# A change to a kernel

A Trainium2 kernel in raw Bass. Each change is traced through the code before it is run; then its result is given, and at the end why.

## The kernel

This version passes the check below. Parts that the changes do not touch are left out, as marked.

~~~python
import concourse.bass as bass
from concourse import mybir
from contextlib import ExitStack
F32 = mybir.dt.float32
F32R = mybir.dt.float32r
F16 = mybir.dt.float16
I32 = mybir.dt.int32
U32 = mybir.dt.uint32
U16 = mybir.dt.uint16
ALU = mybir.AluOpType
ACT = mybir.ActivationFunctionType
AX = mybir.AxisListType
EPS = 1e-5
ROUND = 12582912.0
RSQRT_MAGIC = 1597463007
class Steps:
    def __init__(self, engine, semaphore):
        self.engine, self.semaphore, self.count, self.turns = engine, semaphore, 0, None
    def did(self, instruction):
        instruction.then_inc(self.semaphore, 1)
        self.count += 1
    def join(self):
        self.engine.wait_ge(self.semaphore, self.count if self.turns is None else self.turns + self.count)
    def enter(self, index, first, per_turn):
        self.turns, self.start, self.per_turn = (index - first) * per_turn, self.count, per_turn
    def leave(self, trips):
        assert self.count - self.start == self.per_turn, (self.count, self.start)
        self.turns, self.count = None, self.start + self.per_turn * trips
def gps_layer(nc, x, src, dst, edge_weight1, mW1, mb1, ln_g, ln_b, mW2, mb2, uW1, ub1, uW2, ub2,
              Wqkv, Wout, bout, gamma, beta, Wr, br, W1, b1, W2, b2, out):
    N, D = x.shape
    E = src.shape[0]
    NP = 125
    NB = N // NP
    EC = E // NP
    KD = D // 128
    G = 2
    UE = 128 * G
    TURN = 10
    UNITS = -(-((E + NB * (UE - 1)) // UE) // TURN) * TURN
    TILES = UNITS * G
    SC = 20
    HD = 64
    NQ = Wqkv.shape[0] // 3
    HEADS = NQ // HD
    QC = NQ // 128
    NE, _, HID = W1.shape
    HC = HID // 128
    TOPK = 2
    SLOT_TILES = (TOPK * N + NE * 127) // 128
    KT = TOPK * NB
    HR = NP + 2
    assert NP * NB == N and NP * EC == E and SLOT_TILES % 2 == 0 and D == 256
    dst_table = nc.dram_tensor("dst_table", [N, D], F32).ap()
    sorted_edges = nc.dram_tensor("sorted_edges", [128 * TILES, 4], F32).ap()
    expert_in = nc.dram_tensor("expert_in", [SLOT_TILES * 128, D], F32).ap()
    expert_out = nc.dram_tensor("expert_out", [SLOT_TILES * 128, D], F32).ap()
    ctx = ExitStack()
    with ctx:
        def sem(name):
            return ctx.enter_context(nc.semaphore(name))
        base = (nc.sbuf_base + 31) // 32 * 32
        place, size_of, filled, cursor = {}, {}, {}, [base]
        def region(name, size):
            place[name], size_of[name], filled[name] = cursor[0], size, 0
            cursor[0] += (size + 31) // 32 * 32
        def at(name, shape, dt, owner, byte=0):
            return nc.alloc_sbuf_tensor_at(name, shape, dt, offset=place[owner] + byte)
        def nbytes(shape, dt):
            n = {F16: 2, U16: 2}.get(dt, 4)
            for k in shape[1:]:
                n *= k
            return (n + 31) // 32 * 32
        def inside(name, shape, dt, owner):
            t = at(name, shape, dt, owner, filled[owner])
            filled[owner] += nbytes(shape, dt)
            assert filled[owner] <= size_of[owner], (owner, name, filled[owner])
            return t
        NODE = NB * D * 4
        region("res", NODE)
        region("blocks", NODE)
        assert KD * 128 == D
        region("turned", NODE)
        region("src_hi", NODE)
        region("src_lo", NODE)
        region("edges", TILES * 16 + 512)
        region("work", 34 * 1024)
        region("weights", 32 * 1024)
        region("small", 9600)
        ctx.enter_context(nc.sbuf_tensor("arena", [128, (cursor[0] - base) // 4], F32))
# ... lines 91 to 93 left out
        xnT = at("xnT_t", [128, NB, KD, 128], F32, "turned")
        src_hi = at("src_hi_t", [128, NB, D], F32R, "src_hi")
        src_lo = at("src_lo_t", [128, NB, D], F32R, "src_lo")
        recs = at("recs_t", [128, TILES, 4], F32, "edges")
        rec_sb = at("rec_sb_t", [128, EC, 4], F32, "edges")
        place_u = at("place_u_t", [128, EC], U16, "edges", EC * 16)
        assert 128 * TILES < 65536
        onehot = at("onehot_t", [128, NB, EC], F16, "turned")
        masked = at("masked_t", [128, NB, EC], U16, "turned")
        scanned = at("scanned_t", [128, NB * EC], F16, "work")
        src_i = at("src_i_t", [128, EC], I32, "blocks")
        dst_i = at("dst_i_t", [128, EC], I32, "blocks", 2048)
        blk_f = at("blk_f_t", [128, EC], F32, "blocks", 4096)
        row_f = at("row_f_t", [128, EC], F32, "blocks", 6144)
        rank_f = at("rank_f_t", [128, EC], F32, "blocks", 8192)
        pos_i = at("pos_i_t", [128, EC], I32, "blocks", 10240)
        blk_h = at("blk_h_t", [128, EC], F16, "blocks", 22528)
        low_i = at("low_i_t", [128, EC], I32, "blocks", 12288)
        top_i = at("top_i_t", [128, EC], I32, "blocks", 14336)
        d2_r = at("d2_r_t", [128, EC], F32R, "blocks", 16384)
        d2_f = at("d2_f_t", [128, EC], F32, "blocks", 18432)
        unit_le = at("unit_le_t", [1, UNITS, NB], F16, "work")
        defaults = at("defaults_t", [128, TILES // 10, 4], F32, "blocks", 23552)
        bias_bc = at("bias_bc_t", [128, D], F32, "work", 32768)
        bout_bc = at("bout_bc_t", [128, D], F32, "work", 33792)
# ... lines 119 to 129 left out
        SPLIT = (KD * G - 1) * 128
# ... lines 131 to 137 left out
        x2T = [at(f"x2T{i}", [128, KD, NP], F32, "work", NODE + 1024 * i) for i in range(2)]
        assert 8192 + 4096 * 2 <= NODE
        w1_sb = at("w1_sb_t", [128, NE, KD, HID], F32, "src_hi")
        b1_bc = at("b1_bc_t", [128, NE, HID], F32, "src_hi", 32768)
# ... lines 142 to 171 left out
        iota = s("iota", [128, 256])
        earlier = s("earlier", [128, 128])
        ones = s("ones", [128, 128])
# ... lines 175 to 188 left out
        stats = s("stats", [128, NB, 6])
        meanvar = s("meanvar", [128, NB, 2])
        rstd = s("rstd", [128, NB])
        rowcnt = s("rowcnt", [128, NB])
        cum = s("cum", [128, NB])
        ints = at("ints", [128, NB], I32, "blocks", 24704)
        prefix = s("prefix", [128, NB])
# ... lines 196 to 204 left out
        scat_idx = s("scat_idx", [128, 2, SC], I32)
# ... lines 206 to 239 left out
        scat_rec = inside("scat_rec", [128, 2, SC, 4], F32, "small")
        ps = ctx.enter_context(nc.psum_tensor("ps", [128, 8, 512], F32))
        def bank(b, n=512, rows=128, first=0):
            return ps[0:rows, b, first:first + n]
        edges_in, x_in, mw1_in, bw_in = sem("edges_in"), sem("x_in"), sem("mw1_in"), sem("bw_in")
        wmix_in, small_in, upd_w_in, uw1_in = sem("wmix_in"), sem("small_in"), sem("upd_w_in"), sem("uw1_in")
        defaults_out, zeros_out, recs_in = sem("defaults_out"), sem("zeros_out"), sem("recs_in")
        consts, fills, ident_ok = sem("consts"), sem("fills"), sem("ident_ok")
        dve_step, act_step, pool_step = sem("dve_step"), sem("act_step"), sem("pool_step")
        wT_ps, wT_sb = sem("wT_ps"), sem("wT_sb")
        rowcnt_ok, counts_ps, pos_ok, units_ok = sem("rowcnt_ok"), sem("counts_ps"), sem("pos_ok"), sem("units_ok")
        scattered = [sem(f"scattered{h}") for h in range(2)]
# ... lines 252 to 274 left out
        slot_out = [sem(f"slot_out{k}") for k in range(2)]
        sxT_ps, sxT_sb, sh_ps, sh_pre, sh_sb, shT_ps, shT_lead, shT_sb, sy_ps, sy_sb = (sem(n) for n in (
            "sxT_ps", "sxT_sb", "sh_ps", "sh_pre", "sh_sb", "shT_ps", "shT_lead", "shT_sb", "sy_ps", "sy_sb"))
        pick_in = [sem(f"pick_in{k}") for k in range(4)]
        w2_lead_ok, w2_rest_ok = sem("w2_lead_ok"), sem("w2_rest_ok")
        picked, final_ok, stored = sem("picked"), sem("final_ok"), sem("stored")
        N_CONST, N_FILL = 4, 2
        N_DST = [(NB + 1) // 2, NB // 2]
        SMALL = 9
        CH = [list(range(t, min(t + 4, NB))) for t in range(0, NB, 4)]
        LAST = UNITS + 9
        def here(m, count):
            return not isinstance(m, int) or 0 <= m < count
        def steps(engine, body, first, last, trips_lo, trips_hi, turn):
            for n in range(first, turn * trips_lo):
                body(n, n % turn)
            with engine.Fori(trips_lo, trips_hi) as i:
                for k in range(turn):
                    body(turn * i + k, k)
            for n in range(turn * trips_hi, last):
                body(n, n % turn)
        def after(engine, semaphore, count):
            if not isinstance(count, int) or count > 0:
                engine.wait_ge(semaphore, count)
        def registers(engine, table, first, count, largest):
            _, values = nc.values_load_multi_w_load_instructions(
                table[0:1, bass.ds(first, count)], engines=[engine], min_val=0, max_val=largest,
                skip_runtime_bounds_check_because="the table is written with a minimum against its largest index")
            return values
        def load_blocks(engine, blk, first, k, count):
            if isinstance(first, int):
                skip = max(0, -first)
                first, k, count = first + skip, k + skip, min(count - skip, UNITS - first - skip)
                if count <= 0:
                    return
            blk.update(zip(range(k, k + count), registers(engine, unit_blk, first, count, NB - 1)))
        def load_experts(engine, ex, n, k):
            if k == 0:
                for name, first in (("wide", n), ("late", n - 2)):
                    if isinstance(n, int):
                        low, high = max(first, 0), min(first + 4, SLOT_TILES)
                    else:
                        low, high = first, first + 4
                    if isinstance(n, int) and high <= low:
                        continue
                    count = high - low if isinstance(n, int) else 4
                    skip = low - first if isinstance(n, int) else 0
                    for j, v in enumerate(registers(engine, tile_e, low, count, NE - 1)):
                        ex[name, skip + j] = v
        block = ctx.enter_context(nc.Block())
        @block.sync
        def _(sp):
            sp.dma_start(src_i[0:NP, :], src.rearrange("(p c) -> p c", p=NP)).then_inc(edges_in, 16)
            sp.dma_start(dst_i[0:NP, :], dst.rearrange("(p c) -> p c", p=NP)).then_inc(edges_in, 16)
            sp.dma_start(d2_f[0:NP, :], edge_weight1.rearrange("(p c) a -> p (c a)", p=NP)).then_inc(edges_in, 16)
            sp.dma_start(wkv_nat[:], Wqkv[NQ:3 * NQ, :].rearrange("(q p) c -> p q c", p=128)).then_inc(wmix_in, 16)
            sp.dma_start(wout_nat[:], Wout.rearrange("(o p) f -> p o f", p=128)).then_inc(wmix_in, 16)
            sp.dma_start(wq_nat[:], Wqkv[0:NQ, :].rearrange("(q p) c -> p q c", p=128)).then_inc(wmix_in, 16)
            sp.dma_start(res[0:NP], x.rearrange("(p t) d -> p t d", p=NP)).then_inc(x_in, 16)
            for k in range(KD):
                sp.dma_start(mw1_sb[:, k], mW1[0:2 * D, :].rearrange("(a k p) n -> k p a n", a=2, p=128)[k])\
                  .then_inc(mw1_in, 16)
            sp.dma_start(bw[0:1, :], mb1.rearrange("(a n) -> a n", a=1)).then_inc(bw_in, 16)
            sp.dma_start(bw[1:2, :], mW1[2 * D:2 * D + 1, :]).then_inc(bw_in, 16)
            sp.dma_start(w2c_raw[:], mW2.rearrange("(k p) n -> p k n", p=128)).then_inc(small_in, 16)
            with nc.allow_non_contiguous_dma("vectors of 256 values, one value a partition"):
                for t, v in ((g_col, ln_g), (b_col, ln_b), (ub1_col, ub1), (gamma_col, gamma), (beta_col, beta)):
                    sp.dma_start(t[:], v.rearrange("(k p) -> p k", p=128)).then_inc(small_in, 16)
                sp.dma_start(mb2_bc[:], mb2.partition_broadcast(128)).then_inc(small_in, 16)
                sp.dma_start(wr_sb[:], Wr.rearrange("(k p) e -> p k e", p=128)).then_inc(small_in, 16)
                sp.dma_start(br_bc[:], br.partition_broadcast(128)).then_inc(small_in, 16)
            sp.dma_start(bias_bc[:], ub2.partition_broadcast(128)).then_inc(upd_w_in, 16)
            sp.dma_start(bout_bc[:], bout.partition_broadcast(128)).then_inc(upd_w_in, 16)
            sp.dma_start(uw2_sb[:], uW2.rearrange("(k p) n -> p k n", p=128)).then_inc(upd_w_in, 16)
            sp.wait_ge(fills, N_FILL)
            reps = 10
            sp.dma_start(sorted_edges.rearrange("(p a b) f -> p a (b f)", p=128, a=reps),
                         defaults[:].rearrange("p b f -> p (b f)").unsqueeze(1)
                         .broadcast_to([128, reps, TILES // 10 * 4])).then_inc(defaults_out, 16)
            reps = SLOT_TILES * D // 2048
            sp.dma_start(expert_in.rearrange("(p s) d -> p (s d)", p=128).rearrange("p (a b) -> p a b", a=reps),
                         zero_rows[:].unsqueeze(1).broadcast_to([128, reps, 2048])).then_inc(zeros_out, 16)
            for t in range(NB):
                sp.wait_ge(dst_sb, t + 1)
                sp.dma_start(dst_table.rearrange("(p t) d -> p t d", p=NP)[:, t, :], dst_stage[t % 2][0:NP, :])\
                  .then_inc(dst_out[t % 2], 16)
            sp.wait_ge(mixG_sb, KD)
            sp.dma_start(uw1_sb[:], uW1.rearrange("(k p) n -> p k n", p=128)).then_inc(uw1_in, 16)
            for h in range(2):
                sp.wait_ge(scattered[h], 16 * EC // 2)
            sp.dma_start(recs[:], sorted_edges.rearrange("(p t) f -> p t f", p=128)).then_inc(recs_in, 16)
            sp.wait_ge(pre_ps, UNITS)
            for e in range(NE):
                sp.dma_start(w1_sb[:, e], W1[e].rearrange("(k p) h -> p k h", p=128)).then_inc(w1_in, 16)
            sp.dma_start(b1_bc[:].rearrange("p e h -> p (e h)"),
                         b1.rearrange("e h -> (e h)").partition_broadcast(128)).then_inc(w1_in, 16)
            sp.wait_ge(x2_ok, NB)
            for e in range(NE):
                sp.dma_start(w2_sb[:, e], W2[e].rearrange("(k p) n -> p k n", p=128)).then_inc(w2_in, 16)
            sp.dma_start(b2_bc[:].rearrange("p e n -> p (e n)"),
                         b2.rearrange("e n -> (e n)").partition_broadcast(128)).then_inc(w2_in, 16)
            sp.wait_ge(sent, 16 * KT)
            def slots_step(n, k):
                after(sp, sxT_ps, n - 3)
                sp.dma_start(slot_x[k][:], expert_in[bass.ts(n, 128), :]).then_inc(slot_in[k], 16)
            steps(sp, slots_step, 0, SLOT_TILES, 1, SLOT_TILES // 4, 4)
            for g in range(5):
                sp.wait_ge(final_ok, 5 * (g + 1))
                sp.dma_start(out.rearrange("(p t) d -> p t d", p=NP)[:, 5 * g:5 * g + 5, :],
                             res[0:NP, 5 * g:5 * g + 5, :]).then_inc(stored, 16)
            sp.wait_ge(stored, 16 * 5)
        @block.gpsimd
        def _(pool):
            st = Steps(pool, pool_step)
            st.did(pool.iota(iota[:], [[1, 256]], channel_multiplier=0, allow_small_or_imprecise_dtypes=True))
            st.did(pool.memset(ident[:], 0.0))
            st.did(pool.memset(ones[:], 1.0))
            st.did(pool.memset(eps_col[:], EPS))
            st.did(pool.memset(defaults[:], 0.0))
            st.join()
            pool.affine_select(out=ident[:], in_=ident[:], compare_op=ALU.not_equal, fill=1.0, base=0,
                               pattern=[[-1, 128]], channel_multiplier=1).then_inc(consts, 1)
            pool.affine_select(out=earlier[:], in_=ones[:], compare_op=ALU.is_gt, fill=0.0, base=0,
                               pattern=[[1, 128]], channel_multiplier=-1).then_inc(consts, 1)
            st.did(pool.affine_select(out=bw_sel[:], in_=ones[0:2, :], compare_op=ALU.is_ge, fill=0.0, base=0,
                                      pattern=[[1, 128]], channel_multiplier=-NP))
            pool.memset(defaults[:, :, 1:2], -1.0).then_inc(fills, 1)
            pool.memset(zero_rows[:], 0.0).then_inc(fills, 1)
            st.join()
            pool.affine_select(out=bw_sel[:], in_=bw_sel[:], compare_op=ALU.is_ge, fill=0.0, base=NP - 1,
                               pattern=[[-1, 128]], channel_multiplier=NP).then_inc(consts, 1)
            pool.memset(eps2_col[:], EPS * EPS).then_inc(consts, 1)
            pool.wait_ge(pos_ok, 1)
            pool.wait_ge(defaults_out, 16)
            def carry_wait(k):
                st.did(pool.tensor_tensor(fence[:, k:k + 1], eps_col[0:1, :], eps_col[0:1, :], ALU.add))
            def scatter_group(i):
                for h in range(2):
                    after(pool, scattered[h], i * 16 * SC)
                    st.did(pool.tensor_copy(scat_idx[0:NP, h, :], place_u[0:NP, bass.ds(SC * (2 * i + h), SC)]))
                    st.did(pool.tensor_copy(scat_rec[0:NP, h], rec_sb[0:NP, bass.ds(SC * (2 * i + h), SC), :]))
                    st.join()
                    carry_wait(h)
                    for c in range(SC):
                        pool.indirect_dma_start(
                            out=sorted_edges, out_offset=bass.IndirectOffsetOnAxis(scat_idx[0:NP, h, c:c + 1], 0),
                            in_=scat_rec[0:NP, h, c, :], in_offset=None).then_inc(scattered[h], 16)
            scatter_group(0)
            pool.wait_ge(pos_ok, 2)
            with pool.Fori(1, EC // (2 * SC)) as i:
                st.enter(i, 1, 6)
                scatter_group(i)
            st.leave(EC // (2 * SC) - 1)
            pool.wait_ge(recs_in, 16)
            pool.wait_ge(mixG_sb, KD)
            for i in range(2):
                pool.wait_ge(dst_out[i], 16 * N_DST[i])
            HALF = TURN // 2
            LATER = 3
            def edge_weights(m, k):
                if here(m, UNITS):
                    after(pool, sum_ps, m - TURN + 1)
                    pool.tensor_tensor(hot[:, k, :, NP:HR], recs[:, bass.ds(G * m, G), 2:4],
                                       ones[:, 0:G * 2].rearrange("p (a b) -> p a b", a=G), ALU.mult)\
                        .then_inc(hot_weight, 1)
            def edge_group(i):
                for k in range(TURN):
                    half = k // HALF
                    if k % HALF == 0:
                        for q in range(k, k + HALF):
                            after(pool, row_in[q], 32 * i)
                        st.did(pool.tensor_copy(stage_idx[:, half, :],
                                                recs[:, bass.ds(G * (TURN * i + k), TURN), 0]))
                        st.join()
                    after(pool, msg1n_sb, TURN * (i - 1) + k + 1)
# ... lines 450 to 468 left out
            for k in range(TOPK):
                for t in range(NB):
                    pool.indirect_dma_start(
                        out=expert_in, out_offset=bass.IndirectOffsetOnAxis(slot_i[0:NP, k, t:t + 1], 0),
                        in_=xm[0:NP, t, :], in_offset=None).then_inc(sent, 16)
            def slots_step(n, k):
                pool.wait_ge(sy_sb, n + 1)
                pool.dma_start(expert_out[bass.ts(n, 128), :], slot_y[k % 2][:]).then_inc(slot_out[k % 2], 16)
            steps(pool, slots_step, 0, SLOT_TILES, 1, SLOT_TILES // 4, 4)
            for i in range(2):
                pool.wait_ge(slot_out[i], 16 * SLOT_TILES // 2)
            for t in range(NB):
                if t >= 4:
                    pool.wait_ge(picked, t - 3)
                for k in range(TOPK):
                    pool.indirect_dma_start(
                        out=pick[t % 4][0:NP, k, :], out_offset=None, in_=expert_out,
                        in_offset=bass.IndirectOffsetOnAxis(slot_i[0:NP, k, t:t + 1], 0))\
                        .then_inc(pick_in[t % 4], 16)
        @block.tensor
        def _(pe):
            def turn(out_, in_, rows):
                return pe.transpose(out_, in_, ident[0:rows, 0:rows])
            pe.wait_ge(consts, N_CONST)
            pe.wait_ge(wmix_in, 48)
            for c in range(KD):
                for q in range(2 * QC):
                    m = turn(bank(4 - 2 * c + q // 4, 128, first=q % 4 * 128), wkv_nat[:, q, c * 128:c * 128 + 128], 128)
                m.then_inc(wT_ps, 1)
            for j in range(QC):
                for o in range(KD):
                    m = turn(bank(j // 2, 128, first=j % 2 * D + o * 128), wout_nat[:, o, j * 128:j * 128 + 128], 128)
            m.then_inc(wT_ps, 1)
            pe.wait_ge(rowcnt_ok, 1)
            pe.matmul(bank(6, NB), earlier[0:NP, :], rowcnt[0:NP, :], start=True, stop=True)
            pe.matmul(bank(6, NB, first=32), ones[0:NP, :], rowcnt[0:NP, :], start=True, stop=True).then_inc(counts_ps, 1)
            pe.wait_ge(wrg_ok, 1)
            for k in range(KD):
                pe.matmul(bank(7, NE, first=256), ones[:], wrc[:, k, :], start=(k == 0), stop=(k == KD - 1))
            for k in range(KD):
                m = pe.matmul(bank(7, NE, first=288), beta_bc[:, k, :], wr_sb[:, k, :], start=(k == 0), stop=(k == KD - 1))
            for k in range(KD):
# ... lines 511 to 516 left out
            def turn_xn(t):
                pe.wait_ge(xn_ok, t + 1)
                if t >= 2:
                    pe.wait_ge(xnT_sb, t - 1)
                for k in range(KD):
                    m = turn(bank(t % 2, NP, first=k * NP), xn[0:NP, t, k * 128:k * 128 + 128], NP)
                m.then_inc(xnT_ps, 1)
            def tables(t):
# ... lines 525 to 528 left out
                for a in range(2):
                    o = bank(2 + 2 * a + t % 2, D)
                    for k in range(KD):
                        m = pe.matmul(o, xnT[:, t, k, :], mw1_sb[:, k, a, :], start=(k == 0),
                                      stop=(a == 1 and k == KD - 1))
                    if a == 0:
                        pe.matmul(o, bw_sel[:], bw[:], start=False, stop=True)
# ... lines 536 to 543 left out
            def dots(t):
                pe.wait_ge(kn_ok, t + 1)
                pe.wait_ge(v_sb, t + 1)
                for j in range(QC):
                    m = pe.matmul(bank(6, 128, first=128 * j), v_n[t % 2][0:NP, j * 128:j * 128 + 128],
                                  k_n[t % 2][0:NP, j * 128:j * 128 + 128], start=(t == 0 and j == 0), stop=(t == NB - 1),
                                  skip_group_check=True)
                m.then_inc(dots_ps, 1)
# ... lines 552 to 664 left out
            def turn_sums(c):
                if c >= 1:
                    pe.wait_ge(aggT_sb, c)
                for k in range(KD):
                    for i, t in enumerate(CH[c]):
                        m = turn(bank(k, NP, first=i * NP), agg[0:NP, t, k * 128:k * 128 + 128], NP)
                m.then_inc(aggT_ps, 1)
            def hidden(c):
                pe.wait_ge(aggT_sb, c + 1)
                if c >= 1:
                    pe.wait_ge(hid_pre, c)
                for f in range(KD):
                    for k in range(KD):
                        m = pe.matmul(bank(2 + f, len(CH[c]) * NP), uw1_sb[:, KD + k, f * 128:f * 128 + 128],
                                      aggT[c % 2][:, k, 0:len(CH[c]), :], start=(k == 0), stop=(k == KD - 1))
                m.then_inc(hid_ps, 1)
            def turn_x2(t):
                pe.wait_ge(x2_ok, t + 1)
                if t >= 1:
                    pe.wait_ge(x2T_sb, t)
                for k in range(KD):
                    m = turn(bank(6, NP, first=k * NP), res[0:NP, t, k * 128:k * 128 + 128], NP)
                m.then_inc(x2T_ps, 1)
            def route(t):
                pe.wait_ge(x2T_sb, t + 1)
                for k in range(KD):
                    m = pe.matmul(bank(7, NE, rows=NP, first=t * NE), x2T[t % 2][:, k, :], wrc[:, k, :],
                                  start=(k == 0), stop=(k == KD - 1))
                m.then_inc(logit_ps, 1)
# ... lines 694 to 716 left out
            pe.matmul(bank(3, NE * KT, rows=NP), earlier[0:NP, 0:NP], flat, start=True, stop=True)
            pe.matmul(bank(4, NE * KT, rows=NP), ones[0:NP, 0:NP], flat, start=True, stop=True).then_inc(route_ps, 1)
            pe.wait_ge(w1_in, 16 * (NE + 1))
            pe.wait_ge(w2_rest_ok, NE)
# ... lines 721 to 762 left out
        def stage_dst(act, t):
            act.wait_ge(tab_ps, t + 1)
            if t >= 2:
                act.wait_ge(dst_out[t % 2], 16 * (t // 2))
            act.activation(dst_stage[t % 2][0:NP, :], bank(4 + t % 2, D, rows=NP), ACT.Copy).then_inc(dst_sb, 1)
        @block.scalar
        def _(act):
            A = act.activation
# ... lines 771 to 775 left out
            A(woutT[:].rearrange("p j n -> p (j n)"), ps[:, 0:2, :].rearrange("p a n -> p (a n)"), ACT.Copy)\
                .then_inc(wT_sb, 1)
            act.wait_ge(consts, N_CONST)
            act.wait_ge(var_ok, 1)
            A(rstd[0:NP], meanvar[0:NP, :, 1], ACT.Sqrt, bias=eps_col[0:NP, :]).then_inc(sd_ok, 1)
# ... lines 781 to 852 left out
            def copy_sums(c):
                act.wait_ge(aggT_ps, c + 1)
                if c >= 2:
                    act.wait_ge(hid_ps, c - 1)
                A(aggT[c % 2][:, :, 0:len(CH[c]), :].rearrange("p k i n -> p k (i n)"), ps[:, 0:2, 0:len(CH[c]) * NP],
                  ACT.Copy).then_inc(aggT_sb, 1)
            def copy_x2(t):
                act.wait_ge(x2T_ps, t + 1)
                if t >= 2:
                    act.wait_ge(logit_ps, t - 1)
                A(x2T[t % 2][:].rearrange("p k n -> p (k n)"), bank(6, KD * NP), ACT.Copy).then_inc(x2T_sb, 1)
# ... lines 864 to 885 left out
            def slots_step(n, k):
                m_ = n + 1
                if here(m_, SLOT_TILES):
                    act.wait_ge(sxT_ps, m_ + 1)
                    after(act, sh_ps, m_ - 1)
# ... lines 891 to 894 left out
                m_ = n - 1
                if here(m_, SLOT_TILES):
                    act.wait_ge(shT_ps, m_ + 1)
                    after(act, sy_ps, m_ - 1)
                    A(slot_hT[(k + 1) % 2][:].rearrange("p c n -> p (c n)"), bank(3 + (k + 1) % 2), ACT.Copy)\
                        .then_inc(shT_lead, 1)
                if here(n, SLOT_TILES):
                    act.wait_ge(sh_pre, n + 1)
                    A(slot_h[k % 2][:], slot_h[k % 2][:], ACT.Gelu).then_inc(sh_sb, 1)
            steps(act, slots_step, -1, SLOT_TILES + 1, 1, SLOT_TILES // 4 - 1, 4)
        @block.vector
        def _(dve):
            st = Steps(dve, dve_step)
            def step(ins):
                st.did(ins)
                st.join()
            R = slice(0, NP)
            dve.wait_ge(edges_in, 48)
            dve.wait_ge(consts, N_CONST)
            step(dve.tensor_copy(rank_f[R], src_i[R]))
            step(dve.tensor_scalar(row_f[R], rank_f[R], 1.0 / NB, 0.5 / NB - 0.5, ALU.mult, ALU.add))
            step(dve.tensor_scalar(row_f[R], row_f[R], ROUND, None, ALU.add))
            step(dve.tensor_scalar(row_f[R], row_f[R], -ROUND, None, ALU.add))
            step(dve.scalar_tensor_tensor(blk_f[R], row_f[R], -float(NB), rank_f[R], ALU.mult, ALU.add))
            step(dve.tensor_copy(blk_h[R], blk_f[R]))
            for b in range(NB):
                st.did(dve.tensor_scalar(onehot[R, b, :], blk_h[R], float(b), None, ALU.is_equal))
            st.join()
            flat = onehot[R].rearrange("p b c -> p (b c)")
            step(dve.tensor_tensor_scan(scanned[R], flat, flat, 0.0, ALU.add, ALU.bypass))
            last = scanned[R].rearrange("p (b c) -> p b c", b=NB)[:, :, EC - 1]
            step(dve.tensor_copy(cum[R], last))
            step(dve.tensor_copy(rowcnt[R, 0:1], cum[R, 0:1]))
            st.did(dve.tensor_tensor(rowcnt[R, 1:NB], cum[R, 1:NB], cum[R, 0:NB - 1], ALU.subtract))
            st.join()
            step(dve.tensor_tensor(cum[R], cum[R], rowcnt[R], ALU.subtract))
            dve.tensor_copy(stats[R, 0, 0:1], cum[R, 0:1]).then_inc(rowcnt_ok, 1)
            step(dve.tensor_copy(rec_sb[R, :, 0], dst_i[R]))
            step(dve.tensor_copy(rec_sb[R, :, 1], row_f[R]))
            step(dve.tensor_copy(d2_r[R], d2_f[R]))
            step(dve.tensor_copy(rec_sb[R, :, 2], d2_r[R].bitcast(F32)))
            step(dve.tensor_tensor(rec_sb[R, :, 3], d2_f[R], d2_r[R].bitcast(F32), ALU.subtract))
            dve.wait_ge(counts_ps, 1)
            step(dve.tensor_copy(prefix[:], bank(6, NB)))
            step(dve.tensor_scalar(ends[:], bank(6, NB, first=32), float(UE - 1), None, ALU.add))
            step(dve.tensor_copy(ints[:], ends[:]))
            step(dve.tensor_scalar(ints[:], ints[:], 8, None, ALU.logical_shift_right))
            step(dve.tensor_copy(nunits[:], ints[:]))
            step(dve.tensor_tensor_scan(ends[:], nunits[:], nunits[:], 0.0, ALU.add, ALU.bypass))
            step(dve.tensor_tensor(nunits[:], ends[:], nunits[:], ALU.subtract))
            step(dve.scalar_tensor_tensor(prefix[:], nunits[:], float(UE), prefix[:], ALU.mult, ALU.add))
            step(dve.scalar_tensor_tensor(prefix[R], prefix[R], -1.0, cum[R], ALU.add, ALU.subtract))
            for first, end in ((0, 2 * SC), (2 * SC, EC)):
                C = slice(first, end)
                for b in range(NB):
                    st.did(dve.scalar_tensor_tensor(masked[R, b, C], scanned[R, b * EC + first:b * EC + end],
                                                    prefix[R, b:b + 1], onehot[R, b, C], ALU.add, ALU.mult))
                st.join()
                step(dve.tensor_reduce(rank_f[R, C], masked[R, :, C].rearrange("p b c -> p c b"), AX.X, ALU.add))
                step(dve.tensor_copy(pos_i[R, C], rank_f[R, C]))
                step(dve.tensor_scalar(low_i[R, C], pos_i[R, C], 127, None, ALU.bitwise_and))
                step(dve.tensor_scalar(top_i[R, C], pos_i[R, C], 7, None, ALU.logical_shift_right))
                step(dve.tensor_copy(rank_f[R, C], low_i[R, C]))
                step(dve.tensor_copy(blk_f[R, C], top_i[R, C]))
                step(dve.scalar_tensor_tensor(rank_f[R, C], rank_f[R, C], float(TILES), blk_f[R, C],
                                              ALU.mult, ALU.add))
                dve.tensor_copy(place_u[R, C], rank_f[R, C]).then_inc(pos_ok, 1)
            step(dve.tensor_tensor(unit_le[:], ends[0:1].unsqueeze(1).broadcast_to([1, UNITS, NB]),
                                   iota[0:1, 0:UNITS].unsqueeze(2).broadcast_to([1, UNITS, NB]), ALU.is_le))
            step(dve.tensor_reduce(unit_f[:], unit_le[:], AX.X, ALU.add))
            step(dve.tensor_scalar(unit_f[:], unit_f[:], float(NB - 1), None, ALU.min))
            step(dve.tensor_copy(unit_blk[:], unit_f[:]))
            step(dve.tensor_copy(unit_f[:], unit_blk[:]))
            dve.memset(nw_t[:], 1.0).then_inc(units_ok, 1)
            dve.wait_ge(small_in, 16 * SMALL)
            for k in range(KD):
                st.did(dve.tensor_scalar(w2c[:, k, :], w2c_raw[:, k, :], g_col[:, k:k + 1], None, ALU.mult))
            step(dve.tensor_tensor(b_col[:], b_col[:], g_col[:], ALU.subtract))
            for k in range(KD):
                st.did(dve.tensor_scalar(lb_bc[:, k, :], ones[:], b_col[:, k:k + 1], None, ALU.mult))
            for k in range(KD):
                st.did(dve.tensor_scalar(wrc[:, k, :], wr_sb[:, k, :], gamma_col[:, k:k + 1], None, ALU.mult))
                st.did(dve.tensor_scalar(beta_bc[:, k, :], ones[:], beta_col[:, k:k + 1], None, ALU.mult))
            st.join()
            dve.memset(nw_t[:], 0.0).then_inc(wrg_ok, 1)
            dve.wait_ge(router_ps, 1)
            step(dve.tensor_tensor(shift[:], bank(7, D), mb2_bc[:], ALU.add))
            for k in range(KD):
                st.did(dve.scalar_tensor_tensor(w2c[:, k, :], shift[:], 1.0 / D, w2c[:, k, :], ALU.mult, ALU.add))
            step(dve.tensor_scalar(cum[:, 0:NE], bank(7, NE, first=256), -1.0 / D, None, ALU.mult))
            for k in range(KD):
                st.did(dve.tensor_tensor(wrc[:, k, :], wrc[:, k, :], cum[:, 0:NE], ALU.add))
            st.did(dve.tensor_tensor(logit0[:], bank(7, NE, first=288), br_bc[:], ALU.add))
            st.join()
# ... lines 989 to 992 left out
            def block_stats(t):
                step(dve.bn_stats(stats[R, t, :], res[R, t, :]))
                st.did(dve.bn_aggr(meanvar[R, t, :], stats[R, t, :]))
# ... lines 996 to 1005 left out
            for t in range(NB):
                dve.tensor_scalar(xn[R, t, :], res[R, t, :], meanvar[R, t, 0:1], rstd[R, t:t + 1],
                                  ALU.subtract, ALU.mult).then_inc(xn_ok, 1)
            dve.wait_ge(zeros_out, 16)
            for t in range(NB):
# ... lines 1011 to 1018 left out
            dve.tensor_tensor(heads, heads, wmean[:].unsqueeze(2).broadcast_to([128, KD * 2 * HEADS, HD]),
                              ALU.subtract).then_inc(wkv_centered, 1)
            dve.wait_ge(upd_w_in, 48)
            step(dve.tensor_tensor(bias_bc[:], bias_bc[:], bout_bc[:], ALU.add))
            for t in range(NB):
# ... lines 1024 to 1035 left out
                dve.tensor_tensor(k_n[t % 2][R].rearrange("p (h d) -> p h d", d=HD),
                                  ps[R, b, :].rearrange("p (h d) -> p h d", d=HD),
                                  kv_rs[R].unsqueeze(2).broadcast_to([NP, HEADS, HD]), ALU.mult).then_inc(kn_ok, 1)
                st.did(dve.tensor_tensor(res[R, t, :], res[R, t, :], xn[R, t, :], ALU.add))
            dve.wait_ge(dots_ps, NB)
# ... lines 1041 to 1052 left out
            def rstd_step(q, s, pair_exists):
# ... lines 1054 to 1069 left out
                elif q == 13:
                    dve.tensor_scalar(nw_b[:, s:s + 2, :], nw_b[:, s:s + 2, :], 1.0, None, ALU.add).then_inc(rstd_ok, 1)
                    return
                elif part == 0:
# ... lines 1074 to 1079 left out
            def edge_step(n, k, turn_rows):
# ... lines 1081 to 1086 left out
                if here(m_, UNITS):
                    after(dve, sum_ps, m_ - TURN + 1)
                    rows = recs[:, bass.ds(G * m_, G), 1:2]
                    dve.tensor_tensor(hot[:, kk, :, 0:NP], iota[:, 0:NP].unsqueeze(1).broadcast_to([128, G, NP]),
                                      rows.broadcast_to([128, G, NP]), ALU.is_equal).then_inc(hot_ready, 1)
                if k % 2:
                    rstd_step(0, slot, pair_on)
# ... lines 1094 to 1137 left out
            dve.tensor_copy(ident_r[:], ident[:]).then_inc(w2_split, 1)
            dve.wait_ge(recs_in, 16)
            for n in range(-1, TURN):
                edge_step(n, n % TURN, 32)
# ... lines 1142 to 1150 left out
            def add_hidden(c):
                blocks = CH[c]
                dve.wait_ge(hid_ps, c + 1)
                if c >= 2:
                    dve.wait_ge(upd_ps, 4 * (c - 1))
                for f in range(KD):
                    m = dve.tensor_tensor(hidT[c % 2][:, f, 0:len(blocks), :],
                                          bank(2 + f, len(blocks) * NP).rearrange("p (i n) -> p i n", n=NP),
                                          xnT[:, blocks[0]:blocks[0] + len(blocks), f, 0:NP], ALU.add)
                    if f == 0:
                        st.did(m)
                m.then_inc(hid_pre, 1)
# ... lines 1163 to 1185 left out
            step(dve.reciprocal(rstd[R], rstd[R]))
            dve.scalar_tensor_tensor(nbias[R], meanvar[R, :, 0], -1.0, rstd[R], ALU.mult, ALU.mult).then_inc(rstd2_ok, 1)
            dve.wait_ge(logit_ps, NB)
            step(dve.tensor_tensor(logits[R], bank(7, NB * NE, rows=NP).rearrange("p (t e) -> p t e", e=NE),
# ... lines 1190 to 1196 left out
            st.join()
            dve.tensor_tensor(wtmp[R], top_v[R, :, 1], top_v[R, :, 0], ALU.subtract).then_inc(gap_ok, 1)
            for k in range(TOPK):
                st.did(dve.tensor_copy(top_f[R, k, :], top_e[R, :, k]))
# ... lines 1201 to 1237 left out
            for e in range(NE):
                dve.wait_ge(w2_lead_ok, e + 1)
                dve.tensor_tensor(w2_rest[:, e], w2_sb[:, e], w2_lead[:, e].bitcast(F32), ALU.subtract).then_inc(w2_rest_ok, 1)
            dve.wait_ge(w1_in, 16 * (NE + 1))
            dve.wait_ge(w2_in, 16 * (NE + 1))
# ... lines 1243 to 1271 left out
            for t in range(NB):
# ... lines 1273 to 1275 left out
                dve.scalar_tensor_tensor(res[R, t, :], pick[t % 4][R, 1, :], wgt[R, 1, t:t + 1], res[R, t, :],
                                         ALU.mult, ALU.add).then_inc(final_ok, 1)
                dve.wait_ge(final_ok, t + 1)
                dve.memset(nw_t[:], 0.0).then_inc(picked, 1)
_INS = ['x', 'src', 'dst', 'edge_weight1', 'L0_gnn_mW1', 'L0_gnn_mb1', 'L0_gnn_ln_g', 'L0_gnn_ln_b', 'L0_gnn_mW2',
# ... lines 1281 to 1283 left out
def kernel(**inputs):
# ... lines 1285 to 1290 left out
    for name in _INS:
        a = _np.ascontiguousarray(inputs[name])
        arrays[f"in_{name}_dram"] = a
        args.append(nc.dram_tensor(f"in_{name}_dram", a.shape, _mybir.dt.from_np(a.dtype), kind="ExternalInput").ap())
    out = nc.dram_tensor("out_0_dram", inputs["x"].shape, _mybir.dt.float32, kind="ExternalOutput").ap()
# ... lines 1296 to 1299 left out
~~~

## The check

Each version is built for the chip and then run in the instruction-level simulator with its race detector on. The run must end, and the outputs must be finite and agree with the reference within bounds. A version can fail by a data race, a semaphore race, a deadlock, NaN or inf, wrong values, a read of memory that it has not written, or a refusal by the build. The simulator fills memory that was never written with NaN and refuses most reads of bytes that still belong to an earlier tile.

## Change 1, to the kernel above

~~~diff
--- before.py
+++ after.py
@@ -32,14 +32,15 @@
     E = src.shape[0]
     NP = 125
     NB = N // NP
-    EC = E // NP
+    EC = -(-(-(-E // 128)) // 28) * 28
+    EDGE_PADS = 128 * EC - E
     KD = D // 128
     G = 2
     UE = 128 * G
     TURN = 10
     UNITS = -(-((E + NB * (UE - 1)) // UE) // TURN) * TURN
     TILES = UNITS * G
-    SC = 20
+    SC = 14
     HD = 64
     NQ = Wqkv.shape[0] // 3
     HEADS = NQ // HD
@@ -50,9 +51,9 @@
     SLOT_TILES = (TOPK * N + NE * 127) // 128
     KT = TOPK * NB
     HR = NP + 2
-    assert NP * NB == N and NP * EC == E and SLOT_TILES % 2 == 0 and D == 256
+    assert NP * NB == N and 0 <= EDGE_PADS < EC and EC % (2 * SC) == 0 and SLOT_TILES % 2 == 0 and D == 256
     dst_table = nc.dram_tensor("dst_table", [N, D], F32).ap()
-    sorted_edges = nc.dram_tensor("sorted_edges", [128 * TILES, 4], F32).ap()
+    sorted_edges = nc.dram_tensor("sorted_edges", [128 * TILES + EDGE_PADS, 4], F32).ap()
     expert_in = nc.dram_tensor("expert_in", [SLOT_TILES * 128, D], F32).ap()
     expert_out = nc.dram_tensor("expert_out", [SLOT_TILES * 128, D], F32).ap()
     ctx = ExitStack()
@@ -97,7 +98,7 @@
         recs = at("recs_t", [128, TILES, 4], F32, "edges")
         rec_sb = at("rec_sb_t", [128, EC, 4], F32, "edges")
         place_u = at("place_u_t", [128, EC], U16, "edges", EC * 16)
-        assert 128 * TILES < 65536
+        assert 128 * TILES + EDGE_PADS < 65536
         onehot = at("onehot_t", [128, NB, EC], F16, "turned")
         masked = at("masked_t", [128, NB, EC], U16, "turned")
         scanned = at("scanned_t", [128, NB * EC], F16, "work")
@@ -107,6 +108,7 @@
         row_f = at("row_f_t", [128, EC], F32, "blocks", 6144)
         rank_f = at("rank_f_t", [128, EC], F32, "blocks", 8192)
         pos_i = at("pos_i_t", [128, EC], I32, "blocks", 10240)
+        dump_f = at("dump_f_t", [128, EC], F32, "blocks", 20480)
         blk_h = at("blk_h_t", [128, EC], F16, "blocks", 22528)
         low_i = at("low_i_t", [128, EC], I32, "blocks", 12288)
         top_i = at("top_i_t", [128, EC], I32, "blocks", 14336)
@@ -278,7 +280,7 @@
         pick_in = [sem(f"pick_in{k}") for k in range(4)]
         w2_lead_ok, w2_rest_ok = sem("w2_lead_ok"), sem("w2_rest_ok")
         picked, final_ok, stored = sem("picked"), sem("final_ok"), sem("stored")
-        N_CONST, N_FILL = 4, 2
+        N_CONST, N_FILL = 5, 2
         N_DST = [(NB + 1) // 2, NB // 2]
         SMALL = 9
         CH = [list(range(t, min(t + 4, NB))) for t in range(0, NB, 4)]
@@ -324,9 +326,9 @@
         block = ctx.enter_context(nc.Block())
         @block.sync
         def _(sp):
-            sp.dma_start(src_i[0:NP, :], src.rearrange("(p c) -> p c", p=NP)).then_inc(edges_in, 16)
-            sp.dma_start(dst_i[0:NP, :], dst.rearrange("(p c) -> p c", p=NP)).then_inc(edges_in, 16)
-            sp.dma_start(d2_f[0:NP, :], edge_weight1.rearrange("(p c) a -> p (c a)", p=NP)).then_inc(edges_in, 16)
+            for t, v in ((src_i, src), (dst_i, dst), (d2_f, edge_weight1.rearrange("e a -> (e a)"))):
+                sp.dma_start(t[0:127, :], v[0:127 * EC].rearrange("(p c) -> p c", p=127)).then_inc(edges_in, 16)
+                sp.dma_start(t[127:128, :], v[E - EC:E].rearrange("(p c) -> p c", p=1)).then_inc(edges_in, 16)
             sp.dma_start(wkv_nat[:], Wqkv[NQ:3 * NQ, :].rearrange("(q p) c -> p q c", p=128)).then_inc(wmix_in, 16)
             sp.dma_start(wout_nat[:], Wout.rearrange("(o p) f -> p o f", p=128)).then_inc(wmix_in, 16)
             sp.dma_start(wq_nat[:], Wqkv[0:NQ, :].rearrange("(q p) c -> p q c", p=128)).then_inc(wmix_in, 16)
@@ -348,7 +350,7 @@
             sp.dma_start(uw2_sb[:], uW2.rearrange("(k p) n -> p k n", p=128)).then_inc(upd_w_in, 16)
             sp.wait_ge(fills, N_FILL)
             reps = 10
-            sp.dma_start(sorted_edges.rearrange("(p a b) f -> p a (b f)", p=128, a=reps),
+            sp.dma_start(sorted_edges[0:128 * TILES].rearrange("(p a b) f -> p a (b f)", p=128, a=reps),
                          defaults[:].rearrange("p b f -> p (b f)").unsqueeze(1)
                          .broadcast_to([128, reps, TILES // 10 * 4])).then_inc(defaults_out, 16)
             reps = SLOT_TILES * D // 2048
@@ -361,8 +363,8 @@
             sp.wait_ge(mixG_sb, KD)
             sp.dma_start(uw1_sb[:], uW1.rearrange("(k p) n -> p k n", p=128)).then_inc(uw1_in, 16)
             for h in range(2):
-                sp.wait_ge(scattered[h], 16 * EC // 2)
-            sp.dma_start(recs[:], sorted_edges.rearrange("(p t) f -> p t f", p=128)).then_inc(recs_in, 16)
+                sp.wait_ge(scattered[h], 16 * (EC // 2))
+            sp.dma_start(recs[:], sorted_edges[0:128 * TILES].rearrange("(p t) f -> p t f", p=128)).then_inc(recs_in, 16)
             sp.wait_ge(pre_ps, UNITS)
             for e in range(NE):
                 sp.dma_start(w1_sb[:, e], W1[e].rearrange("(k p) h -> p k h", p=128)).then_inc(w1_in, 16)
@@ -390,10 +392,15 @@
             st.did(pool.memset(ident[:], 0.0))
             st.did(pool.memset(ones[:], 1.0))
             st.did(pool.memset(eps_col[:], EPS))
+            st.did(pool.iota(dump_f[:], [[1, EC]], base=128 * TILES, channel_multiplier=0,
+                              allow_small_or_imprecise_dtypes=True))
             st.did(pool.memset(defaults[:], 0.0))
             st.join()
             pool.affine_select(out=ident[:], in_=ident[:], compare_op=ALU.not_equal, fill=1.0, base=0,
                                pattern=[[-1, 128]], channel_multiplier=1).then_inc(consts, 1)
+            pool.affine_select(out=dump_f[:], in_=dump_f[:], compare_op=ALU.is_ge, fill=0.0,
+                               base=EDGE_PADS - 1 - 127 * 1024, pattern=[[-1, EC]], channel_multiplier=1024)\
+                .then_inc(consts, 1)
             pool.affine_select(out=earlier[:], in_=ones[:], compare_op=ALU.is_gt, fill=0.0, base=0,
                                pattern=[[1, 128]], channel_multiplier=-1).then_inc(consts, 1)
             st.did(pool.affine_select(out=bw_sel[:], in_=ones[0:2, :], compare_op=ALU.is_ge, fill=0.0, base=0,
@@ -411,14 +418,14 @@
             def scatter_group(i):
                 for h in range(2):
                     after(pool, scattered[h], i * 16 * SC)
-                    st.did(pool.tensor_copy(scat_idx[0:NP, h, :], place_u[0:NP, bass.ds(SC * (2 * i + h), SC)]))
-                    st.did(pool.tensor_copy(scat_rec[0:NP, h], rec_sb[0:NP, bass.ds(SC * (2 * i + h), SC), :]))
+                    st.did(pool.tensor_copy(scat_idx[:, h, :], place_u[:, bass.ds(SC * (2 * i + h), SC)]))
+                    st.did(pool.tensor_copy(scat_rec[:, h], rec_sb[:, bass.ds(SC * (2 * i + h), SC), :]))
                     st.join()
                     carry_wait(h)
                     for c in range(SC):
                         pool.indirect_dma_start(
-                            out=sorted_edges, out_offset=bass.IndirectOffsetOnAxis(scat_idx[0:NP, h, c:c + 1], 0),
-                            in_=scat_rec[0:NP, h, c, :], in_offset=None).then_inc(scattered[h], 16)
+                            out=sorted_edges, out_offset=bass.IndirectOffsetOnAxis(scat_idx[:, h, c:c + 1], 0),
+                            in_=scat_rec[:, h, c, :], in_offset=None).then_inc(scattered[h], 16)
             scatter_group(0)
             pool.wait_ge(pos_ok, 2)
             with pool.Fori(1, EC // (2 * SC)) as i:
@@ -500,8 +507,8 @@
                     m = turn(bank(j // 2, 128, first=j % 2 * D + o * 128), wout_nat[:, o, j * 128:j * 128 + 128], 128)
             m.then_inc(wT_ps, 1)
             pe.wait_ge(rowcnt_ok, 1)
-            pe.matmul(bank(6, NB), earlier[0:NP, :], rowcnt[0:NP, :], start=True, stop=True)
-            pe.matmul(bank(6, NB, first=32), ones[0:NP, :], rowcnt[0:NP, :], start=True, stop=True).then_inc(counts_ps, 1)
+            pe.matmul(bank(6, NB), earlier[:], rowcnt[:], start=True, stop=True)
+            pe.matmul(bank(6, NB, first=32), ones[:], rowcnt[:], start=True, stop=True).then_inc(counts_ps, 1)
             pe.wait_ge(wrg_ok, 1)
             for k in range(KD):
                 pe.matmul(bank(7, NE, first=256), ones[:], wrc[:, k, :], start=(k == 0), stop=(k == KD - 1))
@@ -909,31 +916,31 @@
                 st.did(ins)
                 st.join()
             R = slice(0, NP)
-            dve.wait_ge(edges_in, 48)
+            dve.wait_ge(edges_in, 96)
             dve.wait_ge(consts, N_CONST)
-            step(dve.tensor_copy(rank_f[R], src_i[R]))
-            step(dve.tensor_scalar(row_f[R], rank_f[R], 1.0 / NB, 0.5 / NB - 0.5, ALU.mult, ALU.add))
-            step(dve.tensor_scalar(row_f[R], row_f[R], ROUND, None, ALU.add))
-            step(dve.tensor_scalar(row_f[R], row_f[R], -ROUND, None, ALU.add))
-            step(dve.scalar_tensor_tensor(blk_f[R], row_f[R], -float(NB), rank_f[R], ALU.mult, ALU.add))
-            step(dve.tensor_copy(blk_h[R], blk_f[R]))
+            step(dve.tensor_copy(rank_f[:], src_i[:]))
+            step(dve.tensor_scalar(row_f[:], rank_f[:], 1.0 / NB, 0.5 / NB - 0.5, ALU.mult, ALU.add))
+            step(dve.tensor_scalar(row_f[:], row_f[:], ROUND, None, ALU.add))
+            step(dve.tensor_scalar(row_f[:], row_f[:], -ROUND, None, ALU.add))
+            step(dve.scalar_tensor_tensor(blk_f[:], row_f[:], -float(NB), rank_f[:], ALU.mult, ALU.add))
+            step(dve.tensor_tensor(blk_h[:], blk_f[:], dump_f[:], ALU.add))
             for b in range(NB):
-                st.did(dve.tensor_scalar(onehot[R, b, :], blk_h[R], float(b), None, ALU.is_equal))
+                st.did(dve.tensor_scalar(onehot[:, b, :], blk_h[:], float(b), None, ALU.is_equal))
             st.join()
-            flat = onehot[R].rearrange("p b c -> p (b c)")
-            step(dve.tensor_tensor_scan(scanned[R], flat, flat, 0.0, ALU.add, ALU.bypass))
-            last = scanned[R].rearrange("p (b c) -> p b c", b=NB)[:, :, EC - 1]
-            step(dve.tensor_copy(cum[R], last))
-            step(dve.tensor_copy(rowcnt[R, 0:1], cum[R, 0:1]))
-            st.did(dve.tensor_tensor(rowcnt[R, 1:NB], cum[R, 1:NB], cum[R, 0:NB - 1], ALU.subtract))
+            flat = onehot[:].rearrange("p b c -> p (b c)")
+            step(dve.tensor_tensor_scan(scanned[:], flat, flat, 0.0, ALU.add, ALU.bypass))
+            last = scanned[:].rearrange("p (b c) -> p b c", b=NB)[:, :, EC - 1]
+            step(dve.tensor_copy(cum[:], last))
+            step(dve.tensor_copy(rowcnt[:, 0:1], cum[:, 0:1]))
+            st.did(dve.tensor_tensor(rowcnt[:, 1:NB], cum[:, 1:NB], cum[:, 0:NB - 1], ALU.subtract))
             st.join()
-            step(dve.tensor_tensor(cum[R], cum[R], rowcnt[R], ALU.subtract))
-            dve.tensor_copy(stats[R, 0, 0:1], cum[R, 0:1]).then_inc(rowcnt_ok, 1)
-            step(dve.tensor_copy(rec_sb[R, :, 0], dst_i[R]))
-            step(dve.tensor_copy(rec_sb[R, :, 1], row_f[R]))
-            step(dve.tensor_copy(d2_r[R], d2_f[R]))
-            step(dve.tensor_copy(rec_sb[R, :, 2], d2_r[R].bitcast(F32)))
-            step(dve.tensor_tensor(rec_sb[R, :, 3], d2_f[R], d2_r[R].bitcast(F32), ALU.subtract))
+            step(dve.tensor_tensor(cum[:], cum[:], rowcnt[:], ALU.subtract))
+            dve.tensor_copy(stats[:, 0, 0:1], cum[:, 0:1]).then_inc(rowcnt_ok, 1)
+            step(dve.tensor_copy(rec_sb[:, :, 0], dst_i[:]))
+            step(dve.tensor_copy(rec_sb[:, :, 1], row_f[:]))
+            step(dve.tensor_copy(d2_r[:], d2_f[:]))
+            step(dve.tensor_copy(rec_sb[:, :, 2], d2_r[:].bitcast(F32)))
+            step(dve.tensor_tensor(rec_sb[:, :, 3], d2_f[:], d2_r[:].bitcast(F32), ALU.subtract))
             dve.wait_ge(counts_ps, 1)
             step(dve.tensor_copy(prefix[:], bank(6, NB)))
             step(dve.tensor_scalar(ends[:], bank(6, NB, first=32), float(UE - 1), None, ALU.add))
@@ -943,22 +950,22 @@
             step(dve.tensor_tensor_scan(ends[:], nunits[:], nunits[:], 0.0, ALU.add, ALU.bypass))
             step(dve.tensor_tensor(nunits[:], ends[:], nunits[:], ALU.subtract))
             step(dve.scalar_tensor_tensor(prefix[:], nunits[:], float(UE), prefix[:], ALU.mult, ALU.add))
-            step(dve.scalar_tensor_tensor(prefix[R], prefix[R], -1.0, cum[R], ALU.add, ALU.subtract))
+            step(dve.scalar_tensor_tensor(prefix[:], prefix[:], -1.0, cum[:], ALU.add, ALU.subtract))
             for first, end in ((0, 2 * SC), (2 * SC, EC)):
                 C = slice(first, end)
                 for b in range(NB):
-                    st.did(dve.scalar_tensor_tensor(masked[R, b, C], scanned[R, b * EC + first:b * EC + end],
-                                                    prefix[R, b:b + 1], onehot[R, b, C], ALU.add, ALU.mult))
+                    st.did(dve.scalar_tensor_tensor(masked[:, b, C], scanned[:, b * EC + first:b * EC + end],
+                                                    prefix[:, b:b + 1], onehot[:, b, C], ALU.add, ALU.mult))
                 st.join()
-                step(dve.tensor_reduce(rank_f[R, C], masked[R, :, C].rearrange("p b c -> p c b"), AX.X, ALU.add))
-                step(dve.tensor_copy(pos_i[R, C], rank_f[R, C]))
-                step(dve.tensor_scalar(low_i[R, C], pos_i[R, C], 127, None, ALU.bitwise_and))
-                step(dve.tensor_scalar(top_i[R, C], pos_i[R, C], 7, None, ALU.logical_shift_right))
-                step(dve.tensor_copy(rank_f[R, C], low_i[R, C]))
-                step(dve.tensor_copy(blk_f[R, C], top_i[R, C]))
-                step(dve.scalar_tensor_tensor(rank_f[R, C], rank_f[R, C], float(TILES), blk_f[R, C],
+                step(dve.tensor_reduce(rank_f[:, C], masked[:, :, C].rearrange("p b c -> p c b"), AX.X, ALU.add))
+                step(dve.tensor_copy(pos_i[:, C], rank_f[:, C]))
+                step(dve.tensor_scalar(low_i[:, C], pos_i[:, C], 127, None, ALU.bitwise_and))
+                step(dve.tensor_scalar(top_i[:, C], pos_i[:, C], 7, None, ALU.logical_shift_right))
+                step(dve.tensor_copy(rank_f[:, C], low_i[:, C]))
+                step(dve.tensor_copy(blk_f[:, C], top_i[:, C]))
+                step(dve.scalar_tensor_tensor(rank_f[:, C], rank_f[:, C], float(TILES), blk_f[:, C],
                                               ALU.mult, ALU.add))
-                dve.tensor_copy(place_u[R, C], rank_f[R, C]).then_inc(pos_ok, 1)
+                dve.tensor_tensor(place_u[:, C], rank_f[:, C], dump_f[:, C], ALU.add).then_inc(pos_ok, 1)
             step(dve.tensor_tensor(unit_le[:], ends[0:1].unsqueeze(1).broadcast_to([1, UNITS, NB]),
                                    iota[0:1, 0:UNITS].unsqueeze(2).broadcast_to([1, UNITS, NB]), ALU.is_le))
             step(dve.tensor_reduce(unit_f[:], unit_le[:], AX.X, ALU.add))
~~~

### Trace

1. Hunks in order.
- Sizes: `EC` rounded up to a multiple of 28, new `EDGE_PADS`, `SC` 20 to 14, new asserts, `sorted_edges` gains `EDGE_PADS` rows.
- New `dump_f` in region "blocks" at byte 20480.
- `N_CONST` 4 to 5.
- Six edge loads replace three; `edges_in` goes to 96.
- The defaults DMA and the `recs` load slice `sorted_edges[0:128 * TILES]`.
- Pool: an iota and an `affine_select` on `dump_f`, the latter incrementing `consts`.
- `scatter_group` covers 128 partitions.
- The count matmuls contract over 128 partitions.
- The DVE sort chain goes from `R` to all partitions; `blk_h` and `place_u` become adds with `dump_f`.

2. Sizes. The output loop stores 5 groups of 5 blocks, so NB = 25 and N = 3125. E is not printed. The old assert makes it a multiple of 125, whole scatter groups make the old EC a multiple of 40, and `128 * TILES < 65536` bounds it. E = 50000 satisfies both versions: old EC 400; new EC = ceil(391/28)*28 = 392, `EDGE_PADS` = 50176 - 50000 = 176, below 392. Neighbours such as 45000 (352 to 364, pads 1592) or 55000 (430 to 448, pads 2344) would trip the assert, so the constants point at 50000; this stays an inference. UNITS = 56375//256 = 220, TILES = 440, 128*TILES = 56320, and 56320 + 176 = 56496 < 65536. 392 % 28 = 0.

3. Does `dump_f` overlap a neighbour? It takes 392*4 = 1568 bytes, 20480 to 22048. `d2_f` ends at 18432 + 1568 = 20000 and `blk_h` starts at 22528. `blk_h` ends at 23312, below `defaults` at 23552, which ends at 24256; `ints` is at 24704. NODE is 25600. Names in left-out lines could sit in "blocks" too. A later whole-region tenant would already have to wait for `rank_f` at 8192, whose last read is the same instruction that last reads `dump_f`. Only an unseen small tenant of 20000 to 22528 could object, and none is printed.

4. Other buffers: `rec_sb` 6272 bytes, `place_u` at 6272 to 7056, within 440*16 + 512 = 7552. `onehot` and `masked` 19600 each in "turned", `scanned` 19600 in "work": all shrink from 20000. `scat_idx` and `scat_rec` shrink. No space question remains.

5. Are the loads complete and consistent? Rows 0 to 126 take `v[0:127 * EC]`, edges 0 to 49783. Row 127 takes `v[E - EC:E]`, edges 49608 to 49999. The first 49784 - 49608 = 176 columns of row 127 therefore duplicate row 126. Three tensors times two DMAs times 16 is 96, exactly the `dve.wait_ge(edges_in, 96)`. The full total is needed, so the Trainium skill's warning about DMAs sharing a semaphore (an intermediate count tells nothing) does not bite.

6. Does `dump_f` mark exactly those 176? The iota gives 56320 + c on every partition. The select condition is 175 - 127*1024 + 1024p - c >= 0. For p = 127 it is c <= 175: kept. For p = 126 it is -849 - c: filled with 0. `earlier` uses the same keep-where-true convention (ones kept where m - p > 0). Marked columns 0 to 175 of row 127 match step 5.

7. Order on Pool. The iota is `st.did`, then `st.join()` precedes the select, so the cross-instruction dependence is waited for. `consts` increments: ident, dump_f, earlier, the second bw_sel select, eps2_col: five, equal to `N_CONST`. DVE waits for all five before its first read of `dump_f`. All printed waits use the name. Operands are SBUF fp32, legal for GpSimd. The select's base -129873 and multiplier 1024 are larger than elsewhere; the values are exact in fp32, and no printed rule limits them.

8. `blk_h` is fp16: for pads, is 56320 + c + blk finite? The maximum is 56495 + 24 = 56519, below 65504. Rounding to steps of 32 cannot make it equal to any b in 0..24. For other edges the add is of 0 and blk is exact. So pads have zero one-hots in every block and count nowhere in `scanned`, `cum` or `rowcnt`.

9. Counts. `rowcnt` and `cum` now have all 128 partitions written by DVE before `rowcnt_ok`. Its increment comes from the dummy `stats` copy, which follows joined steps. `earlier[:]` and `ones[:]` are [128,128], written by Pool, and PE waited for `consts`. Contraction over 128 gives exclusive prefixes for partition 127 too. PSUM outputs already covered 128 rows; the banks are the same, start=True on each, disjoint columns 0..24 and 32..56, with no second accumulating matmul in either group.

10. Positions. Real edge: scan + prefix - 1 - cum, below 56320, fits U16. `masked` shares bytes with `onehot`, written element for element where read, and the second column chunk is untouched by the first. Pad: (scan + prefix)*0 = 0, so `rank_f` 0, low and top 0, place = 0 + 56320 + c, at most 56495, within U16. Real edges add 0. All 128*392 targets are distinct, so the skill's unique-index rule for an indirect scatter holds. The highest index 56495 is the last row of 56496: in bounds.

11. Scatter. Group 0 covers columns 0..27, which `pos_ok` 1 releases since `2 * SC` = 28; `pos_ok` 2 covers 28..391. Fori(1, 14): i = 1 waits for scattered[h] >= 224, i.e. 14 DMAs of group 0; i = 7 waits for 1568; i = 13 for 2912 and uses columns 364..391. Per turn, 2*(two copies + fence) = 6 steps, matching `st.enter(i, 1, 6)`. Total per h: 14*14 = 196 DMAs, 3136, equal to `16 * (EC // 2)`. Only then does `recs` overwrite `rec_sb`'s bytes. The join precedes each group's DMAs. `rec_sb` rows 125..127 are written by DVE before `pos_ok`, so no NaN row is scattered.

12. Could unwritten DRAM be read? Dump rows lie at 56320 and above; defaults fill rows 0..56319 as 128*10*44, and `recs` reads just those. `pool.wait_ge(defaults_out, 16)` still orders fill before scatter.

13. Later users of `R` slices keep 125 rows. `stats` column 0 gains a dummy on rows 125..127, and `bn_stats` is for R only. `ends`, `nunits` were already 128-partition. The unit table depends on totals, which equal E per block as before; record order within a block changes, which only affects summation rounding. edge_group, edge_step, kernel, rstd_step, slots_step and tables are partly left out, and the changed names do not enter their printed parts.

14. Weighing. No fault was found. The riskiest new access is `dump_f` read at `place_u`, closed by `N_CONST` 5 with five increments and by the sort's use of `rank_f` under the same release. Residual risk is an unseen tenant at 20480, an unprinted E, or a builder limit on the select. The forecast is a pass.

Verdict before the run: it passes the check (chance of passing: 88 in 100).

### Result

The version passed the check. It also gave the right result on a Trainium2 chip.

## Why change 1 passed

A near version failed with a data race:

~~~text
RaceCondition: Single-core race (core 0)
WRITE(sorted_edges) without proper synchronization with prior op WRITE(sorted_edges) that updates scattered0 to 16, but this WRITE only waited on scattered0 >= 0. Both are SDMA packets (numbered per (queue, engine) ring, over the whole run, in the order their producers registered them): prior is packet #0 on SWDGE queue 0 (qPoolDynamic) engine 15; current is packet #1 on SWDGE queue 0 (qPoolDynamic) engine 15: same ring (engine 15), but no packet from #0 up to (not including) #1 carries DMB or WB, and a bit on the later packet itself orders nothing before it. Remedy: DMB or WB on the earlier p [cut]
[cut]
~~~

From that version to this one:

~~~diff
--- before.py
+++ after.py
@@ -54,5 +54,5 @@
     assert NP * NB == N and 0 <= EDGE_PADS < EC and EC % (2 * SC) == 0 and SLOT_TILES % 2 == 0 and D == 256
     dst_table = nc.dram_tensor("dst_table", [N, D], F32).ap()
-    sorted_edges = nc.dram_tensor("sorted_edges", [128 * TILES + 1, 4], F32).ap()
+    sorted_edges = nc.dram_tensor("sorted_edges", [128 * TILES + EDGE_PADS, 4], F32).ap()
     expert_in = nc.dram_tensor("expert_in", [SLOT_TILES * 128, D], F32).ap()
     expert_out = nc.dram_tensor("expert_out", [SLOT_TILES * 128, D], F32).ap()
@@ -99,5 +99,5 @@
         rec_sb = at("rec_sb_t", [128, EC, 4], F32, "edges")
         place_u = at("place_u_t", [128, EC], U16, "edges", EC * 16)
-        assert 128 * TILES < 65536
+        assert 128 * TILES + EDGE_PADS < 65536
         onehot = at("onehot_t", [128, NB, EC], F16, "turned")
         masked = at("masked_t", [128, NB, EC], U16, "turned")
@@ -393,11 +393,12 @@
             st.did(pool.memset(ones[:], 1.0))
             st.did(pool.memset(eps_col[:], EPS))
-            st.did(pool.memset(dump_f[:], 0.0))
+            st.did(pool.iota(dump_f[:], [[1, EC]], base=128 * TILES, channel_multiplier=0,
+                              allow_small_or_imprecise_dtypes=True))
             st.did(pool.memset(defaults[:], 0.0))
             st.join()
             pool.affine_select(out=ident[:], in_=ident[:], compare_op=ALU.not_equal, fill=1.0, base=0,
                                pattern=[[-1, 128]], channel_multiplier=1).then_inc(consts, 1)
-            pool.affine_select(out=dump_f[:], in_=dump_f[:], compare_op=ALU.is_ge, fill=float(128 * TILES),
-                               base=127 * 1024 - EDGE_PADS, pattern=[[1, EC]], channel_multiplier=-1024)\
+            pool.affine_select(out=dump_f[:], in_=dump_f[:], compare_op=ALU.is_ge, fill=0.0,
+                               base=EDGE_PADS - 1 - 127 * 1024, pattern=[[-1, EC]], channel_multiplier=1024)\
                 .then_inc(consts, 1)
             pool.affine_select(out=earlier[:], in_=ones[:], compare_op=ALU.is_gt, fill=0.0, base=0,
~~~

The easiest place to break was the destination of the 176 duplicate edges in partition 127 (taking E as 50000, which is inferred). `scatter_group` issues 14 indirect DMAs per half with no wait between them; its only wait on `scattered`, `after(pool, scattered[h], i * 16 * SC)`, covers earlier groups (`st.join()` waits only for Pool's own copies). Every destination row must therefore differ between DMAs with no wait between them too.

`pool.iota(dump_f[:], [[1, EC]], base=128 * TILES, ...)` gives column c the value `128 * TILES` + c. The select zeroes all else, and `sorted_edges` has `EDGE_PADS` extra rows to hold them.

The near version used `fill=float(128 * TILES)` and one extra row, so every pad column wrote row `128 * TILES`. Its message reports two writes to `sorted_edges`, the later having waited only for `scattered0 >= 0`, as packets #0 and #1 on engine 15. The columns are not named; likely 0 and 1 of partition 127. The ordering rule comes from the message. The Trainium skill's DMA page agrees: a later descriptor may finish its write before an earlier one, and only the completion semaphore orders them. `recs` never loads the extra rows, so a lost write there would likely not alter the output (near version on a chip: not run).

The trace in hindsight. Step 10 decided it: pad places run from 56320 to 56495, all 128*392 targets are distinct, and the last index lies inside 56496 rows. The uniqueness rule it cites covers one DMA; this case needs distinct rows across DMAs, which the same fact gives. Step 14 named the `dump_f` read as riskiest, whereas the near run points at the pad destinations.

Recounted, one step is false in part. Step 13 says that record order within a block changes, but in both versions an edge's place counts the block's edges in lower partitions and then in earlier columns, and the partitions hold the edges in order. Real records therefore stay in edge order and keep their places. Its "totals, which equal E per block" is also loose: the block totals sum to E, as before. Step 2's E is a guess: 25000 also meets the printed asserts (`EC` 196, pads 88), and the argument holds there too. Step 3 left open an unseen tenant in "blocks", and step 7 a builder limit on the select; the pass settles both for this build. The correct chip run supports the whole.

To carry over. When padded items are scattered by several indirect DMAs with no wait between them, check that their dump destinations differ across those DMAs, not only within one, and that the table and the index type hold every extra row.
